# A change to a kernel

A Trainium2 kernel in Tile. Each change is traced through the code before it is run; then its result is given, and at the end why.

## The reference

~~~python
import numpy as np
import jax
import jax.numpy as jnp
def _softmax(x, axis=-1):
    return jax.nn.softmax(x, axis=axis)
def _gelu(x):
    return jax.nn.gelu(x, approximate=True)
def _silu(x):
    return jax.nn.silu(x)
def _sigmoid(x):
    return jax.nn.sigmoid(x)
def _layernorm(x, axis=-1, eps=1e-5):
    m = jnp.mean(x, axis=axis, keepdims=True)
    v = jnp.var(x, axis=axis, keepdims=True)
    return (x - m) / jnp.sqrt(v + eps)
def _scatter_add(tgt, idx, src, axis=0):
    return tgt.at[idx].add(src)
def _segment_sum(src, seg, n):
    return jax.ops.segment_sum(src, seg, n)
kernel_name = 'mk_adj_preln_d1_adj_1024_bb4573'
def setup_inputs(seed: int = 0):
    np.random.seed(seed)
    _w = jnp.asarray
    def _rec_inputs():
        import jax
        import jax.numpy as jnp
        _gk = jax.random.key(seed)
        x = -0.0002928 + 1 * jax.random.normal(jax.random.fold_in(_gk, 1), (2708, 1024), jnp.float32)
        _a = jax.random.bernoulli(jax.random.fold_in(_gk, 2), 0.0014771, (2708, 2708))
        _af = _a.astype(jnp.float32)
        adj = _af
        return x, adj
    x, adj = _rec_inputs()
    def _L0_gnn_setup():
        import jax, jax.numpy as jnp
        import numpy as np
        import math
        SENT_DIM = 1024
        N_SENT = 4096
        key = jax.random.key(seed)
        ks = jax.random.split(key, 8)
        D = SENT_DIM
        s = 1.0 / math.sqrt(D)
        return {'sent_embed': jax.random.normal(ks[0], (N_SENT, D), dtype=jnp.float32), 'adj_tensor': jax.random.randint(ks[1], (N_SENT, N_SENT), 0, 2).astype(jnp.float32), 'W_q': jax.random.uniform(ks[2], (D, D), jnp.float32, -s, s), 'b_q': jax.random.uniform(ks[3], (D,), jnp.float32, -s, s), 'W_k': jax.random.uniform(ks[4], (D, D), jnp.float32, -s, s), 'b_k': jax.random.uniform(ks[5], (D,), jnp.float32, -s, s), 'W_v': jax.random.uniform(ks[6], (D, D), jnp.float32, -s, s), 'b_v': jax.random.uniform(ks[7], (D,), jnp.float32, -s, s)}
    _L0_gnn_all = _L0_gnn_setup()
    _L0_gnn_in = {k: v for k, v in _L0_gnn_all.items() if k in ('W_q', 'b_q', 'W_k', 'b_k', 'W_v', 'b_v', )}
    del _L0_gnn_all
    return {
        "x": x,
        "adj": adj,
        "L0_gnn_W_q": _L0_gnn_in["W_q"],
        "L0_gnn_b_q": _L0_gnn_in["b_q"],
        "L0_gnn_W_k": _L0_gnn_in["W_k"],
        "L0_gnn_b_k": _L0_gnn_in["b_k"],
        "L0_gnn_W_v": _L0_gnn_in["W_v"],
        "L0_gnn_b_v": _L0_gnn_in["b_v"],
    }
def reference(x, adj, L0_gnn_W_q, L0_gnn_b_q, L0_gnn_W_k, L0_gnn_b_k, L0_gnn_W_v, L0_gnn_b_v):
    import jax
    import jax.numpy as jnp
    def _L0_gnn_ref(sent_embed, adj_tensor, W_q, b_q, W_k, b_k, W_v, b_v):
        import jax, jax.numpy as jnp
        import numpy as np
        import math
        SENT_DIM = 1024
        N_SENT = 4096
        q = sent_embed @ W_q.T + b_q
        k = sent_embed @ W_k.T + b_k
        v = sent_embed @ W_v.T + b_v
        scale = 1.0 / math.sqrt(sent_embed.shape[-1])
        z = scale * (q @ k.T)
        spare_z = z * adj_tensor
        spare_z = jnp.where(spare_z == 0.0, jnp.asarray(-10000.0, spare_z.dtype), spare_z)
        attn = jax.nn.softmax(spare_z, axis=1)
        out = attn @ v
        return jax.nn.relu(out)
    h = jnp.maximum(_layernorm(x, axis=-1), 0.0)
    x = x + _L0_gnn_ref(h, adj, L0_gnn_W_q, L0_gnn_b_q, L0_gnn_W_k, L0_gnn_b_k, L0_gnn_W_v, L0_gnn_b_v)
    return x
~~~

## The kernel

This version passes the check below. Parts that the changes do not touch are left out, as marked.

~~~python
import math
from contextlib import ExitStack, nullcontext
import concourse.bass as bass
import concourse.tile as tile
from concourse import mybir
from concourse.masks import make_identity
from concourse._compat import with_exitstack
from concourse.expressions import smin
FT = mybir.dt.float32
U32 = mybir.dt.uint32
I32 = mybir.dt.int32
U16 = mybir.dt.uint16
AF = mybir.ActivationFunctionType
ALU = mybir.AluOpType
AX = mybir.AxisListType
P = 128
NB = 512
WQ = 1
EPS = 1e-5
MASKED = -10000.0
SLOTS = 16
PARTS = 4
RATE = 0.0014771
TW = 18
ROWS = 7
HIGH = 11
EMPTY = (8, 20)
EARLY = 9
SINGLE = 7
NONE = 1e-30
FAR = 20.0
WIDE = 8
def slot_counts(n, count):
    nodes = 2708
    pmf = [math.comb(nodes, k) * RATE**k * (1 - RATE) ** (nodes - k) for k in range(SLOTS + 1)]
    counts = []
    for t in range(count):
        k = 1
        while k < SLOTS:
            above = max(0.0, 1.0 - sum(pmf[: k + 1]))
            if n * above < 0.01 if t == 0 else n * above + 4 * math.sqrt(n * above * (1 - above)) <= t * P:
# ... lines 42 to 58 left out
):
    nc = tc.nc
    N, D = x.shape
    DC = D // P
    NH = D // NB
    scale = 1.0 / math.sqrt(D)
    tiles = [(t, min(P, N - t)) for t in range(0, N, P)]
    NT = len(tiles)
    FULL = N // P
    REST = N - FULL * P
    assert REST
    K = slot_counts(EARLY * P, EARLY) + slot_counts(N - EARLY * P, FULL - EARLY) + [0]
    PW = N // PARTS
# ... lines 72 to 74 left out
    const = ctx.enter_context(tc.tile_pool(name="const", bufs=1, side="left"))
    dram = ctx.enter_context(tc.tile_pool(name="dram", bufs=1, space=bass.MemoryType.DRAM))
    psum = ctx.enter_context(tc.tile_pool(name="psum", bufs=4, space=bass.MemoryType.PSUM))
    h_dram = dram.tile([N, D], FT, name="h_dram")
    q_dram = dram.tile([EARLY * P, D], FT, name="q_dram")
    q_late = dram.tile([(FULL - EARLY) * P, D], FT, name="q_late")
    u_dram = dram.tile([FULL * P, D], FT, name="u_dram")
    m_dram = dram.tile([2, 2, P, 4, NB], FT, name="m_dram")
    tv_dram = dram.tile([4, P, 4, NB], FT, name="tv_dram")
    c_dram = dram.tile([1, D], FT, name="c_dram")
    bp_dram = dram.tile([1, D], FT, name="bp_dram")
    parts = [(0, EARLY), (EARLY, NT)]
    tab_dram = dram.tile([N, TW], FT, name="tab_dram")
    tail_dram = dram.tile([1, D], FT, name="tail_dram")
    ident = const.tile([P, P], FT, name="ident")
    make_identity(nc, ident)
    eps = const.tile([P, 1], FT, name="eps")
    nc.gpsimd.memset(eps, EPS)
    ones = const.tile([P, P], FT, name="ones")
    nc.gpsimd.memset(ones, 1.0)
    before = const.tile([P, P], FT, name="before")
    nc.gpsimd.affine_select(before, ones, pattern=[[1, P]], compare_op=ALU.is_ge, fill=0.0,
                            base=-1, channel_multiplier=-1)
    bq_sb = const.tile([P, DC], FT, name="bq_sb")
    bk_sb = const.tile([P, DC], FT, name="bk_sb")
    bp_sb = const.tile([P, D], FT, name="bp_sb")
    bb_sb = const.tile([P, 1], FT, name="bb_sb")
    hsum = const.tile([P, D], FT, name="hsum")
    nc.gpsimd.memset(hsum, 0.0)
    keys = const.tile([P, NT, SLOTS], FT, name="keys")
    valid = keys
    nc.vector.memset(keys, 0.0)
    total = const.tile([P, NT], FT, name="total")
    nc.vector.memset(total, 0.0)
    tab = const.tile([P, NT, TW], FT, name="tab")
    ptab = tab
    deg = const.tile([P, NT], FT, name="deg")
    bad = const.tile([P, NT], FT, name="bad")
    cap = const.tile([P, NT], FT, name="cap")
    past = const.tile([P, NT], FT, name="past")
    zall = const.tile([P, NT, SLOTS], FT, name="zall")
    nc.vector.memset(zall, 1.0)
    some_edge = const.tile([P, NT], FT, name="some_edge")
# ... lines 118 to 120 left out
    large = const.tile([P, 2], FT, name="large")
    pos_i = const.tile([P, NT], U32, name="pos_i")
    rows_i = const.tile([P, NT], I32, name="rows_i")
# ... lines 124 to 128 left out
    ND = SLOTS + 2
    down_i = const.tile([P, ND], I32, name="down_i")
    nc.gpsimd.iota(down_i, pattern=[[-1, ND]], base=SLOTS, channel_multiplier=0)
    down = const.tile([P, ND], FT, name="down")
# ... lines 133 to 142 left out
    many = const.tile([P, 1], FT, name="many")
    flag = const.tile([P, 1], I32, name="flag")
    first_i = const.tile([P, PARTS, 8], I32, name="first_i")
    nc.gpsimd.iota(first_i, pattern=[[-PW, PARTS], [0, 8]], base=N, channel_multiplier=0)
    first = const.tile([P, PARTS, 8], FT, name="first")
    nc.vector.tensor_copy(first, first_i)
    ph = ExitStack()
    core = ph.enter_context(tc.tile_pool(name="core", bufs=1, side="right"))
    M = core.tile([P, 2, 2, 4, NB], FT, name="M")
    work = ph.enter_context(tc.tile_pool(name="work", bufs=3, side="right"))
    stat = ph.enter_context(tc.tile_pool(name="stat", bufs=4, side="right"))
    search = ExitStack()
    edge = search.enter_context(tc.tile_pool(name="edge", bufs=1, side="right"))
    adj_sb = []
    for i in range(3):
        adj_sb.append(edge.tile([P, PARTS, PW + 8], FT, name=f"adj{i}"))
        nc.vector.memset(adj_sb[i][:, :, PW:], 1.0)
    def row_tile(name):
        return work.tile([P, D], FT, tag="row", name=name, bufs=ROWS)
    def stats(group):
        G = len(group)
        mv = stat.tile([P, 4, 2], FT, tag="mv", name="mv")
        if tiles[group[-1]][1] < P:
            nc.vector.memset(mv, 1.0)
        xs = []
        for i, t in enumerate(group):
            t0, n = tiles[t]
            xt = row_tile(f"x_{t}")
            nc.sync.dma_start(xt[:n], x[t0:t0 + n, :])
            st = stat.tile([P, NH, 6], FT, tag="st", name="st")
            for s in range(NH):
                nc.vector.bn_stats(st[:n, s, :], xt[:n, s * NB:(s + 1) * NB])
            nc.vector.bn_aggr(mv[:n, i, :], st[:n].rearrange("p s k -> p (s k)"))
            xs.append(xt)
        normed.append((group, xs, mv))
    def root():
        group, xs, mv = normed.pop()
        G = len(group)
        mean, var = mv[:, :G, 0], mv[:, :G, 1]
        r = stat.tile([P, 5, 4], FT, tag="r", name="r")
# ... lines 183 to 188 left out
        nc.vector.scalar_tensor_tensor(r[:, 4, :G], mean, -1.0, r[:, 3, :G], op0=ALU.mult, op1=ALU.mult)
        normed.append((group, xs, r))
    def apply():
        group, xs, r = normed.pop(0)
        for i, t in enumerate(group):
            t0, n = tiles[t]
            xt = xs[i]
            nc.scalar.activation(xt[:n], xt[:n], AF.Relu, bias=r[:n, 4, i:i + 1], scale=r[:n, 3, i:i + 1])
            nc.gpsimd.dma_start(h_dram[t0:t0 + n, :], xt[:n])
            nc.vector.tensor_add(hsum[:n], hsum[:n], xt[:n])
    normed, adj_loads = [], []
    def follow(steps):
        for step in steps.split():
            if step == "a":
                apply()
            elif step == "r":
                root()
            elif step[0] == "s":
                lo, hi = step[1:].split("-")
                stats(range(int(lo), int(hi) + 1))
            else:
                adj_loads.append(edges(int(step[1:])))
    def edges(t):
# ... lines 212 to 214 left out
        sized = edge.tile([P, PARTS, PW], mybir.dt.uint8, tag="sized", name="sized")
        nc.scalar.activation(sized[:n], a[:n, :, :PW], AF.Abs, accum_out=total[:n, t:t + 1])
        at = stat.tile([P, PARTS, 8], U32, tag="at", name="at")
        for g in range(PARTS):
            nc.vector.max_index(at[:n, g, :], ones[:n, 0:8], a[:n, g, :])
        cand = stat.tile([P, PARTS, 8], FT, tag="cand", name="cand")
# ... lines 221 to 227 left out
    def half_turned(xt, s):
        pt = psum.tile([P, 4, P], FT, tag="tp", name="pt")
        for c in range(4):
            k = s * 4 + c
            nc.tensor.transpose(pt[:, c, :], xt[:, k * P:(k + 1) * P], ident)
        return pt
    def turned(xt, name):
        hT = work.tile([P, D], FT, tag="hT", name=f"T_{name}", bufs=2).rearrange("p (c q) -> p c q", q=P)
        for s in range(DC // 4):
            nc.scalar.copy(hT[:, s * 4:(s + 1) * 4, :], half_turned(xt, s))
        return hT
    def seeded(row):
        banks = []
        for h in range(NH):
            banks.append(psum.tile([P, NB], FT, tag="acc", name=f"ps{h}"))
            nc.scalar.copy(banks[h], row[:, h * NB:(h + 1) * NB])
        return banks
    def query(hT, banks, name, first=False, between=(), mid=None):
        q = work.tile([P, D], FT, tag="q", name=f"q_{name}", bufs=4)
        order = [(h, c) for h in range(NH) for c in range(DC)]
        if first:
            order.sort(key=lambda hc: hc[1] >= DC // 2)
        for h, c in order:
            if mid is not None and (h, c) == (1, 3):
                mid(mm)
            mm = nc.tensor.matmul(banks[h], hT[:, c, :], M[:, c // 4, h, c % 4, :], start=False,
                                  stop=(c == DC - 1), skip_group_check=True)
        for h in range(NH):
            if h < len(between):
                follow(between[h])
            nc.scalar.copy(q[:, h * NB:(h + 1) * NB], banks[h])
        return q
    ordered = ExitStack()
    ordered.enter_context(tc.manual_schedule(engines={mybir.EngineType.Activation}))
    with tc.tile_pool(name="w", bufs=1, side="left") as wp:
# ... lines 263 to 265 left out
        for o in range(DC):
            wq_sb.append(wp.tile([P, D], FT, name=f"wq{o}"))
            nc.sync.dma_start(wq_sb[o], wq_rows[o * P:(o + 1) * P, :])
            wk_sb.append(wp.tile([P, D], FT, name=f"wk{o}"))
            for part in (slice(0, NB), slice(NB, D)) if o == 0 else (slice(0, D),):
                nc.scalar.dma_start(wk_sb[o][:, part], wk_rows[o * P:(o + 1) * P, part])
        acc_c = work.tile([P, D], FT, tag="q", name="acc_c", bufs=4)
        acc_b = work.tile([P, D], FT, tag="q", name="acc_b", bufs=4)
# ... lines 274 to 282 left out
        bb = stat.tile([P, DC], FT, tag="bb", name="bb", bufs=1)
        bbs = stat.tile([P, 1], FT, tag="bbs", name="bbs", bufs=1)
# ... lines 285 to 287 left out
        def part_of_m(half, g, tag, between=None, behind=None):
            cols = slice(half * NB, (half + 1) * NB)
            acc = [psum.tile([P, NB], FT, tag=tag, name=f"ps_m{g}{i}") for i in range(4)]
            for o in range(DC):
                for i in range(4):
                    c1 = g * 4 + i
                    lhs = wq_sb[o].rearrange("o (p c) -> o c p", c=DC)[:, c1, :]
                    nc.tensor.matmul(acc[i], lhs, wk_sb[o][:, cols], start=(o == 0), stop=(o == DC - 1))
                if o == DC // 2 and between is not None:
                    between()
            for i in range(4):
                dst = M[:, g, :, i, :].rearrange("q j (c p) -> q j c p", p=P)
                pw = P // NH
                if i == 2 and behind is not None:
                    behind()
                nc.scalar.activation(dst[:, :, :, half * pw:(half + 1) * pw],
                                     acc[i].rearrange("q (p j c) -> q j c p", j=2, c=4), AF.Copy, scale=scale)
        follow("s0-3 e0 r e1 a")
        part_of_m(0, 0, "acc")
        follow("s4-7 e2")
        part_of_m(0, 1, "tp")
        c_sb = row_tile("c_sb")
        for acc_v, dst in ((acc_c, c_sb), (acc_b, bp_sb)):
            for half in range(NH):
                ps = psum.tile([P, NB], FT, tag="acc", name="ps_v")
                nc.tensor.matmul(ps, ones, acc_v[:, half * NB:(half + 1) * NB], start=True, stop=True)
                pw = P // NH
                nc.scalar.copy(dst.rearrange("q (c p) -> q c p", c=DC)[:, :, half * pw:(half + 1) * pw],
                               ps.rearrange("q (p c) -> q c p", c=DC))
        ps = psum.tile([P, NB], FT, tag="tp", name="ps_b")
        nc.tensor.matmul(ps[:, 0:1], ones, bbs, start=True, stop=True)
        nc.scalar.copy(bb_sb, ps[:, 0:1])
        nc.sync.dma_start(c_dram, c_sb[0:1, :])
        nc.sync.dma_start(bp_dram, bp_sb[0:1, :])
        junk = work.tile([P, D], mybir.dt.uint8, tag="junk", name="junk_c", bufs=1)
        nc.vector.scalar_tensor_tensor(junk, c_sb, 1.0, c_sb, op0=ALU.mult, op1=ALU.mult, accum_out=large[:, 0:1])
        nc.vector.tensor_mul(large[:, 1:2], bb_sb, bb_sb)
        nc.vector.tensor_scalar(large[:, 0:1], large[:, 0:1], 250000.0 / D, None, op0=ALU.is_gt)
        nc.vector.tensor_scalar(large[:, 1:2], large[:, 1:2], 10000.0, None, op0=ALU.is_gt)
        follow("r e3 a e4 s8-11 e5 r e6 a s12-13 e7 r e8 a")
        part_of_m(1, 0, "tp")
        h_e = {}
        for t in range(2):
            h_e[t] = row_tile(f"h_e{t}")
            nc.sync.dma_start(h_e[t], h_dram[t * P:(t + 1) * P, :])
        follow("s14-15 e9 r e10 a")
        hT = {}
        def turn_first():
            hT[0] = turned(h_e[0], "e0")
        banks = []
        part_of_m(1, 1, "acc", turn_first, lambda: banks.extend(seeded(bp_sb)))
    low = ExitStack()
    tp = low.enter_context(tc.tile_pool(name="tp", bufs=1, side="left", reuse_waits="tile"))
    T = tp.tile([P, 4, 4, NB], FT, name="T")
    half = low.enter_context(tc.tile_pool(name="half", bufs=1, side="left", reuse_waits="tile"))
    def small(name):
        return half.tile([P, NB], FT, tag="half", name=name, bufs=14)
    def ts_of_m(*which):
        flat = M.rearrange("p i j c w -> p i j (c w)")
        t = T.rearrange("p k c w -> p k (c w)")
        for k in which:
            a, b = ((flat[:, 0, 1], flat[:, 0, 0]), (flat[:, 1, 1], t[:, 0]), (flat[:, 1, 1], flat[:, 0, 1]),
                    (flat[:, 1, 0], t[:, 1]))[k]
            nc.vector.tensor_sub(t[:, k], a, b)
    def gather(dst, src, t, w, n, skip=False):
        off = bass.IndirectOffsetOnAxis(ap=ptab.bitcast(U32)[:n, t, w:w + 1], axis=0)
        if skip:
            return nc.gpsimd.indirect_dma_start(out=dst, out_offset=None, in_=src, in_offset=off,
                                                bounds_check=N - 1, oob_is_err=False)
        return nc.gpsimd.indirect_dma_start(out=dst, out_offset=None, in_=src, in_offset=off)
    q_pairs = [(t, t + 1) for t in range(SINGLE, EARLY, 2)] + [(t, t + 1) for t in range(FULL - 2, EARLY - 1, -2)]
    rows_of = {}
    def first_rows(n):
        rows_of[n + 1] = [row_tile(f"qr_{t}") for t in q_pairs[n + 1]]
        for t, row in zip(q_pairs[n + 1], rows_of[n + 1]):
            last = gather(row, h_dram[:, :], t, SLOTS, P)
        return last
    def tiles_of(lo, hi):
        return list(enumerate(tiles))[lo:hi]
    def put(lo, hi):
        puts = []
        for t, (t0, n) in tiles_of(lo, hi):
            put = nc.gpsimd.indirect_dma_start(
                out=tab_dram[:, :], out_offset=bass.IndirectOffsetOnAxis(ap=pos_i[:n, t:t + 1], axis=0),
                in_=tab[:n, t, :], in_offset=None)
            for other in puts:
                tc.declare_no_dep(put.ins, other.ins, reason="rows of a permutation")
# ... lines 375 to 380 left out
        for load in loads:
            for put in puts:
                tc.add_manual_dep(load.ins, put.ins.name,
# ... lines 384 to 386 left out
    def sort():
        s1 = row_tile("sort")
        s2 = work.tile([P, D], FT, tag="q", name="hot", bufs=4)
        found = s1[:, 0:NT * SLOTS].rearrange("p (t s) -> p t s", s=SLOTS)
        nc.vector.tensor_scalar(found, keys, 0.0, None, op0=ALU.is_gt)
        nc.vector.tensor_reduce(deg, found, AX.X, ALU.add)
        nc.vector.tensor_copy(tab[:, :, SLOTS + 1:SLOTS + 2], deg.unsqueeze(2))
        nc.vector.tensor_tensor(bad, deg, total, op=ALU.not_equal)
        nc.vector.tensor_sub(deg, deg, past)
        nc.vector.tensor_scalar_max(deg, deg, -1.0)
        W = ND * NT
        hot = s2[:, 0:W]
        for lo, hi in parts:
            n = hi - lo
            nc.vector.tensor_tensor(hot[:, ND * lo:ND * hi].rearrange("p (d t) -> p d t", d=ND),
                                    deg[:, lo:hi].unsqueeze(1).to_broadcast([P, ND, n]),
                                    down.unsqueeze(2).to_broadcast([P, ND, n]), op=ALU.is_equal)
        ps_in = psum.tile([P, NB], FT, tag="tp", name="ps_in")
        nc.tensor.matmul(ps_in[:, :W], before, hot, start=True, stop=True)
        ps_all = psum.tile([P, NB], FT, tag="tp", name="ps_all")
        nc.tensor.matmul(ps_all[:, :W], ones, hot, start=True, stop=True)
        nc.vector.tensor_scalar(tab.bitcast(U32)[:, :, 0:SLOTS], keys, -1.0, float(N), op0=ALU.mult, op1=ALU.add)
        cnt = s1[:, 0:W]
        nc.vector.tensor_copy(cnt, ps_all[:, :W])
        run = s1[:, W:2 * W]
        nc.vector.tensor_tensor_scan(run, cnt, cnt, 0.0, op0=ALU.add, op1=ALU.max)
        nc.vector.tensor_sub(run, run, cnt)
        nc.vector.tensor_add(run, run, ps_in[:, :W])
        nc.vector.tensor_mul(run, run, hot)
        for lo, hi in parts:
            nc.vector.tensor_reduce(deg[:, lo:hi], run[:, ND * lo:ND * hi].rearrange("p (d t) -> p t d", d=ND),
                                    AX.X, ALU.add)
        placed = nc.vector.tensor_copy(pos_i, deg)
        put(EARLY, NT)
        with tc.issue_after(first_rows(0).ins):
            loaded = put(0, EARLY)
        with tc.issue_after(loaded.ins):
            first_rows(1)
        return placed
    behind = []
    def blocks(xa, xb):
        ops = {}
        def held(name, bank):
            ops[name] = small(name).rearrange("p (c q) -> p c q", q=P)
            nc.scalar.copy(ops[name], bank)
        def put(name, a, b, op):
            ops[name] = small(name).rearrange("p (c q) -> p c q", q=P)
            behind.append(nc.vector.tensor_tensor(ops[name], a, b, op=op))
        def upper():
            held("a11", half_turned(xa, 0))
            held("a12", half_turned(xa, 1))
        def lower():
            held("a22", half_turned(xb, 1))
            a21 = half_turned(xb, 0)
            put("s1", ops["a22"], a21, ALU.add)
            put("s3", ops["a11"], a21, ALU.subtract)
            put("s2", ops["s1"], ops["a11"], ALU.subtract)
            put("s4", ops["a12"], ops["s2"], ALU.subtract)
        return ops, upper, lower
    work_between = (("e11 s16-17 e12", "r e13 a"), ("e14 s18-19 e15", "r e16 a"), ("e17 s20-21 e18", "r e19 a"),
                    ("e20 e21", ""))
    in_t = T.rearrange("p k (a c) w -> p k a (c w)", a=2)
    rows_h = list(h_e.values()) + [in_t[:, k, a, :] for k in (2, 1, 3) for a in range(2)][:SINGLE - 2]
    placed = []
    def sort_here(mm):
        with tc.issue_after(mm.ins):
            placed.append(sort())
    for t in range(SINGLE):
        if t + 2 < SINGLE:
            nc.sync.dma_start(rows_h[t + 2], h_dram[(t + 2) * P:(t + 3) * P, :])
        if t + 1 < SINGLE:
            hT[t + 1] = turned(rows_h[t + 1], f"e{t + 1}")
        ahead_banks = seeded(bp_sb) if t + 1 < SINGLE else None
        if t == SINGLE - 1:
            ops_of = {0: blocks(*rows_of.pop(0))}
            for part in ops_of[0][1:]:
                part()
        q = query(hT.pop(t), banks, f"e{t}", first=(t == 0), between=work_between[t] if t < 4 else (),
                  mid=sort_here if t == 4 else None)
        nc.scalar.dma_start(q_dram[t * P:(t + 1) * P, :], q)
        banks = ahead_banks
        if t == 3:
            search.close()
            att = ph.enter_context(tc.tile_pool(name="att", bufs=1, side="right", reuse_waits="tile"))
            slots = []
            for i in range(HIGH):
                slots.append(att.tile([P, D], FT, name=f"g{i}"))
            for c in range(4):
                for k, (i, j) in enumerate(((0, 0), (0, 1), (1, 1), (1, 0))):
                    nc.sync.dma_start(slots[2 * c + k // 2][:, k % 2 * NB:(k % 2 + 1) * NB], wv[j][:, i * 4 + c, :])
            for i in range(8, HIGH):
                nc.gpsimd.memset(slots[i], 0.0)
        if t == 5:
            rows_of[0] = [row_tile(f"h_e{k}") for k in range(SINGLE, EARLY)]
            for k, row in enumerate(rows_of[0], SINGLE):
                nc.sync.dma_start(row, h_dram[k * P:(k + 1) * P, :])
            nc.sync.dma_start(m_dram[0, 1], M[:, 0, 1])
    assert len(adj_loads) == NT and not normed
    ordered.close()
    with tc.issue_after(placed[0].ins):
        ts_of_m(0, 2, 1, 3)
        for c in range(4):
            b11, b12 = slots[2 * c][:, :NB], slots[2 * c][:, NB:]
            b22, b21 = slots[2 * c + 1][:, :NB], slots[2 * c + 1][:, NB:]
# ... lines 491 to 493 left out
            nc.vector.tensor_sub(b21, b21, b22)
            for k, r in enumerate((b11, b22, b12, b21)):
                nc.sync.dma_start(tv_dram[k][:, c, :], r)
    nc.vector.tensor_sub(bp_sb[:, NB:], bp_sb[:, NB:], bp_sb[:, :NB])
    free = slots + [M.rearrange("p i j (a c) w -> p i j a (c w)", a=2)[:, 0, 1, a, :] for a in range(2)]
    wanted, g_of, tq = [], {}, {}
    def scatter(y, t, n):
        nc.gpsimd.indirect_dma_start(
            out=out, out_offset=bass.IndirectOffsetOnAxis(ap=ptab.bitcast(U32)[:n, t, SLOTS:SLOTS + 1], axis=0),
            in_=y[:n], in_offset=None)
    def fetch(t):
        assert t in formed
        tq[t] = work.tile([P, D], FT, tag="hT", name=f"pq_{t}", bufs=2)
        if t < EARLY:
            gather(tq[t], q_dram[:, :], t, SLOTS, P)
        else:
            nc.gpsimd.dma_start(tq[t], q_late[(t - EARLY) * P:(t - EARLY + 1) * P, :])
        g_of[t] = []
        wanted.extend((t, s) for s in range(K[t]))
    def fill():
        while wanted and free:
            t, s = wanted.pop(0)
            g = free.pop(0)
            gather(g, h_dram[:, :], t, s, P, skip=True)
            g_of[t].append(g)
    def chained(step):
        with tc.issue_after(chain[-1].ins):
            chain.append(step())
    def scores(t, then):
        k = K[t]
        at[t] = list(range(k))
        for s in range(k):
            fill()
            junk = work.tile([P, D], mybir.dt.uint8, tag="junk", name="junk2", bufs=1)
            chained(lambda: nc.vector.scalar_tensor_tensor(
                junk, g_of[t][s], 1.0, tq[t], op0=ALU.mult, op1=ALU.mult, accum_out=zall[:, t, s:s + 1]))
            if s < k - WIDE:
                free.append(g_of[t][s])
            yield 1.3
        tq.pop(t)
        if k > WIDE:
            g_of[t] = g_of[t][k - WIDE:]
            wanted.extend((t, s) for s in range(k - WIDE))
            at[t] = list(range(k - WIDE, k)) + list(range(k - WIDE))
        if then is not None:
            fetch(then)
        fill()
        w = stat.tile([P, SLOTS + 1], FT, tag="w", name=f"w_{t}")
        if t not in EMPTY:
            nc.scalar.activation(w[:, :k], zall[:, t, 0:k], AF.Exp)
        ws[t] = w
    def weights(t):
        k = K[t]
        z, ok = zall[:, t, 0:k], valid[:, t, 0:k]
        w = ws.pop(t)
        m = stat.tile([P, 4], FT, tag="m", name=f"m_{t}")
        coef = stat.tile([P, SLOTS], FT, tag="coef", name="coef")
        u = row_tile(f"u_{t}")
        if t in EMPTY:
            nc.vector.memset(w[:, 0:1], MASKED)
            nc.vector.tensor_scalar(coef[:, :k], ok, -1.0, -MASKED, op0=ALU.add, op1=ALU.mult)
            nc.vector.tensor_mul(w[:, 1:1 + k], z, ok)
            nc.vector.tensor_add(w[:, 1:1 + k], w[:, 1:1 + k], coef[:, :k])
            nc.vector.tensor_reduce(m[:, 0:1], w[:, 0:1 + k], AX.X, ALU.max, negate=True)
            nc.scalar.activation(w[:, 0:1 + k], w[:, 0:1 + k], AF.Exp, bias=m[:, 0:1], accum_out=m[:, 1:2])
            nc.vector.scalar_tensor_tensor(m[:, 2:3], w[:, 0:1], float(N - 1 - k), m[:, 1:2], op0=ALU.mult, op1=ALU.add)
# ... lines 560 to 571 left out
    def sums(t):
        u, coef = us.pop(t)
        for s in range(0 if t in EMPTY else 1, K[t]):
            fill()
            chained(lambda: nc.vector.scalar_tensor_tensor(
                u, g_of[t][s], coef[:, at[t][s]:at[t][s] + 1], u, op0=ALU.mult, op1=ALU.add))
            free.append(g_of[t][s])
            yield 1.3
        fill()
        g_of.pop(t)
        if near(t):
            held[t] = u
        else:
            nc.gpsimd.dma_start(u_dram[t * P:(t + 1) * P, :], u)
        done.add(t)
    def attention(order):
        fetch(order[0])
        with tc.issue_after(chain[-1].ins):
            for lo, hi in parts:
                nc.vector.tensor_scalar(valid[:, lo:hi], ptab.bitcast(U32)[:, lo:hi, 0:SLOTS], float(N) - 0.5, NONE,
                                        op0=ALU.is_lt, op1=ALU.max)
        after = order[1:] + [None, None]
        yield from scores(order[0], after[0])
        for i, t in enumerate(order):
            nxt = after[i]
            ahead = nxt is not None and K[t] + K[nxt] <= HIGH + 1
            part = scores(nxt, after[i + 1]) if nxt is not None else iter(())
            if ahead:
                for _ in range(2):
                    yield next(part, 0.0)
            weights(t)
            yield 0.6
            if ahead:
                yield from part
            yield from sums(t)
            yield from part
    done, held, at, ws, us = set(), {}, {}, {}, {}
    formed = set()
    order = [7, 6, 5, 4, 20, 19, 8, 18, 17, 3, 16, 15, 2, 14, 13, 12, 11, 0, 9, 1, 10]
    assert sorted(order) == list(range(FULL))
    chain = [behind[-1]]
    stream = attention(order)
    spent, now = [0.0], [0]
    def near(t):
        return any(t in unit[1:] for unit in units[:now[0] + 3] if unit[0] == "o")
    def advance(us):
        spent[0] -= us
        while spent[0] < 0:
            step = next(stream, None)
            if step is None:
                break
            spent[0] += step
    def add_block(bank, a, b, last=True):
        for c in range(4):
            nc.tensor.matmul(bank, a[:, c, :], b[:, c, :], start=False, stop=(c == 3), skip_group_check=True)
    def banks_for(row):
        return_ = []
        for h in range(NH):
            return_.append(psum.tile([P, NB], FT, tag="acc", name=f"ps{h}"))
            nc.scalar.copy(return_[h], row[:, h * NB:(h + 1) * NB])
        return return_
    def multiply(ops, banks, results, after, pause):
        X, Z = banks
        add_block(X, ops["a11"], M[:, 0, 0])
        Y = psum.tile([P, NB], FT, tag="acc", name="psy")
# ... lines 637 to 643 left out
        u2 = small("u2")
# ... lines 645 to 657 left out
        after(6)
    lo, hi = slice(0, NB), slice(NB, D)
    def q_results(ta, tb):
        qa = work.tile([P, D], FT, tag="q", name=f"q_{ta}", bufs=4)
        qb = work.tile([P, D], FT, tag="q", name=f"q_{tb}", bufs=4)
        def store(q, t):
            dst = q_dram[t * P:(t + 1) * P, :] if t < EARLY else q_late[(t - EARLY) * P:(t - EARLY + 1) * P, :]
            nc.sync.dma_start(dst, q)
            formed.add(t)
            if t == EARLY - 1:
                formed.update(range(EARLY))
        def c11(X):
            nc.scalar.copy(qa[:, lo], X)
        def c22(Y, p5):
            nc.vector.tensor_add(qb[:, hi], Y, p5)
        def c12(Z, u2):
            nc.vector.tensor_add(qa[:, hi], Z, u2)
            store(qa, ta)
        def c21(Y):
            nc.scalar.copy(qb[:, lo], Y)
            store(qb, tb)
        return c11, c22, c12, c21
    def add_x(y, t, n=P):
        off = bass.IndirectOffsetOnAxis(ap=ptab.bitcast(U32)[:n, t, SLOTS:SLOTS + 1], axis=0)
        nc.gpsimd.indirect_dma_start(out=y[:n], out_offset=None, in_=x, in_offset=off, compute_op=ALU.add)
    def o_results(ta, tb):
        ya = work.tile([P, D], FT, tag="q", name=f"y_{ta}", bufs=4)
        yb = work.tile([P, D], FT, tag="q", name=f"y_{tb}", bufs=4)
        def c11(X):
            nc.scalar.activation(ya[:, lo], X, AF.Relu)
        def c22(Y, p5):
            nc.vector.tensor_add(p5, Y, p5)
            nc.scalar.activation(yb[:, hi], p5, AF.Relu)
        def c12(Z, u2):
            nc.vector.tensor_add(u2, Z, u2)
            nc.scalar.activation(ya[:, hi], u2, AF.Relu)
            if ta == NT - 2:
                nc.sync.dma_start(tail_dram, ya[P - 1:, :])
            add_x(ya, ta)
            sent.append((ya, ta))
        def c21(Y):
            nc.scalar.activation(yb[:, lo], Y, AF.Relu)
            add_x(yb, tb)
            sent.append((yb, tb))
        return c11, c22, c12, c21
    sent = []
    def send(keep=0):
        while len(sent) > keep:
            y, t = sent.pop(0)
            scatter(y, t, P)
    def tail(t):
        n = tiles[t][1]
        y = work.tile([P, D], FT, tag="q", name=f"y_{t}", bufs=4)
        nc.sync.dma_start(y[:n], tail_dram.to_broadcast([n, D]))
        add_x(y, t, n)
        scatter(y, t, n)
    def of_wv(i, j):
        return wv[j][:, i * 4:(i + 1) * 4, :]
    o_pairs = [(order[i], order[i + 1]) for i in range(0, FULL - 1, 2)]
    alone = order[-1]
    units = [("q",) + p for p in q_pairs] + [("o",) + p for p in o_pairs]
    def load_rows(unit):
        kind, *pair = unit
        rows = []
        for t in pair:
            if t in held:
                rows.append(held.pop(t))
                continue
            rows.append(row_tile(f"{kind}r_{t}"))
            if kind == "q":
                gather(rows[-1], h_dram[:, :], t, SLOTS, P)
            else:
                assert t in done, (t, done)
                nc.sync.dma_start(rows[-1], u_dram[t * P:(t + 1) * P, :])
        return rows
    banks_of = {0: banks_for(bp_sb)}
    for h in range(NH):
        ps_h = psum.tile([P, NB], FT, tag="tp", name="ps_h")
        nc.tensor.matmul(ps_h, ones, hsum[:, h * NB:(h + 1) * NB], start=True, stop=True)
        nc.scalar.copy(hsum[:, h * NB:(h + 1) * NB], ps_h)
    last_q = len(q_pairs) - 1
    for n, unit in enumerate(units):
        kind, ta, tb = unit
        now[0] = n
        if 1 <= n <= 3:
            i, j = ((0, 0), (1, 0), (1, 1))[n - 1]
            nc.sync.dma_start(m_dram[i, j], M[:, i, j])
        share = (17.0 if kind == "q" else 18.0) / 7
        nxt = units[n + 1] if n + 1 < len(units) else None
        results = (q_results if kind == "q" else o_results)(ta, tb)
        def after(i):
            if i in (2, 5):
                send()
            if n:
                advance(share)
            if nxt is not None:
                if i == (0 if n else 4):
                    ops_of[n + 1] = blocks(*rows_of.pop(n + 1))
                    ops_of[n + 1][1]()
                if i == (2 if n else 5):
                    ops_of[n + 1][2]()
                if i == 3:
                    banks_of[n + 1] = banks_for(bp_sb)
                if i == 4 and n and n + 2 < len(units):
                    while units[n + 2][0] == "o" and not done.issuperset(units[n + 2][1:]):
                        advance(1.0)
                    rows_of[n + 2] = load_rows(units[n + 2])
            if n == last_q - 1 and i == 4:
                nc.sync.dma_start(bp_sb, bv.to_broadcast([P, D]))
                nc.vector.tensor_sub(bp_sb[:, NB:], bp_sb[:, NB:], bp_sb[:, :NB])
            for k, at in enumerate(((0, 0), (0, 2), (0, 4), (0, 6), (1, 0), (1, 2), (1, 3))):
                if (n - last_q, i) == at:
                    place, src = ((M[:, 0, 0], of_wv(0, 0)), (T[:, 0], tv_dram[0]), (T[:, 1], tv_dram[1]),
                                  (M[:, 1, 0], of_wv(1, 0)), (T[:, 2], tv_dram[2]), (M[:, 1, 1], of_wv(1, 1)),
                                  (T[:, 3], tv_dram[3]))[k]
                    nc.sync.dma_start(place, src)
# ... lines 774 to 777 left out
    zs = work.tile([P, D], FT, tag="hT", name="zs", bufs=2)
# ... lines 779 to 792 left out
    ps_f = psum.tile([P, NB], FT, tag="tp", name="ps_f")
    nc.tensor.matmul(ps_f[:, 0:1], ones, many, start=True, stop=True)
    nc.vector.tensor_copy(flag, ps_f[:, 0:1])
    y = work.tile([P, D], FT, tag="q", name="y_alone", bufs=4)
# ... lines 797 to 800 left out
    X, Z = banks_for(bp_sb)
# ... lines 802 to 814 left out
    with tc.If(some > 0):
        with tc.tile_pool(name="big", bufs=1, side="right") as big, tc.tile_pool(
            name="gen", bufs=1, side="right"
        ) as gen:
            hT = big.tile([P, DC, N], FT, name="hT_all")
            wv_sb = [big.tile([P, DC, NB], FT, name=f"wv{h}") for h in range(NH)]
            for h in range(NH):
                nc.sync.dma_start(wv_sb[h], wv[h])
            c_sb = big.tile([P, D], FT, name="c_all")
            nc.sync.dma_start(c_sb, c_dram.to_broadcast([P, D]))
            bv_sb = big.tile([P, D], FT, name="bv_all")
            nc.sync.dma_start(bp_sb, bp_dram.to_broadcast([P, D]))
            nc.sync.dma_start(bv_sb, bv.to_broadcast([P, D]))
            for t, (t0, n) in enumerate(tiles):
                ht = gen.tile([P, D], FT, tag="ht", name="g_h")
                nc.sync.dma_start(ht[:n], h_dram[t0:t0 + n, :])
                for s in range(DC // 4):
                    pt = psum.tile([P, 4, P], FT, tag="tp", name="g_pt")
# ... lines 833 to 836 left out
            with tc.For_i(0, NT) as i:
                r0 = nc.snap(smin(i * P, N - P))
                rows = bass.ds(r0, P)
                ht = gen.tile([P, D], FT, tag="ht", name="g_hr")
                nc.sync.dma_start(ht, h_dram[rows, :])
                qT = gen.tile([P, DC, P], FT, tag="qT", name="g_qT")
                for k in range(DC):
                    pt = psum.tile([P, 4, P], FT, tag="tp", name="g_ph")
                    nc.tensor.transpose(pt[:, 0, :], ht[:, k * P:(k + 1) * P], ident)
                    nc.vector.tensor_copy(qT[:, k, :], pt[:, 0, :])
                q = gen.tile([P, D + 1], FT, tag="q", name="g_q")
                junk = gen.tile([P, D], FT, tag="junk", name="g_junk")
# ... lines 849 to 851 left out
                aq = [psum.tile([P, NB], FT, tag="acc", name=f"g_q{h}") for h in range(NH)]
                for c in range(DC):
                    mc = gen.tile([P, D], FT, tag="ht", name="g_m")
# ... lines 855 to 862 left out
                xr = gen.tile([P, D], FT, tag="xr", name="g_x")
                nc.sync.dma_start(xr, x[rows, :])
                s_ = gen.tile([P, N], FT, tag="s", name="g_s")
                nc.sync.dma_start(s_, adj[rows, :])
                m = gen.tile([P, 4], FT, tag="m", name="g_m")
                qT = gen.tile([P, DC, P], FT, tag="qT", name="g_qT")
                for k in range(DC):
                    pt = psum.tile([P, 4, P], FT, tag="tp", name="g_pq")
                    nc.tensor.transpose(pt[:, 0, :], q[:, k * P:(k + 1) * P], ident)
                    nc.vector.tensor_copy(qT[:, k, :], pt[:, 0, :])
                for b0 in range(0, N, NB):
                    w = min(NB, N - b0)
                    ps = psum.tile([P, NB], FT, tag="acc", name="g_ps")
# ... lines 876 to 879 left out
                    pen = gen.tile([P, NB], FT, tag="pen", name="g_pen")
# ... lines 881 to 885 left out
                pT = gen.tile([P, NT, P], FT, tag="pT", name="g_pT")
                for kc, (k0, kn) in enumerate(tiles):
                    pt = psum.tile([P, 4, P], FT, tag="tp", name="g_pp")
                    nc.tensor.transpose(pt[:kn, 0, :], s_[:, k0:k0 + kn], ident)
                    nc.vector.tensor_copy(pT[:kn, kc, :], pt[:kn, 0, :])
                au = [psum.tile([P, NB], FT, tag="acc", name=f"g_u{h}") for h in range(NH)]
                for kc, (k0, kn) in enumerate(tiles):
                    hk = gen.tile([P, D], FT, tag="ht", name="g_hk")
# ... lines 894 to 897 left out
                u = gen.tile([P, D + 1], FT, tag="q", name="g_uu")
                for h in range(NH):
                    nc.vector.tensor_copy(u[:, h * NB:(h + 1) * NB], au[h])
                for k in range(DC):
                    pt = psum.tile([P, 4, P], FT, tag="tp", name="g_pu")
                    nc.tensor.transpose(pt[:, 0, :], u[:, k * P:(k + 1) * P], ident)
                    nc.vector.tensor_copy(qT[:, k, :], pt[:, 0, :])
                y = gen.tile([P, D], FT, tag="junk", name="g_y")
                for h in range(NH):
                    cols = slice(h * NB, (h + 1) * NB)
                    ps = psum.tile([P, NB], FT, tag="acc", name="g_po")
# ... lines 909 to 915 left out
    def weight(w, cols):
        w = np.asarray(w).T
        d, e = w.shape
        return w.reshape(d // P, P, e // cols, cols).transpose(2, 1, 0, 3)
    def column(b):
        return np.asarray(b).reshape(-1, P).T
# ... lines 922 to 932 left out
def kernel(**inputs):
# ... lines 934 to 940 left out
    for name, a in _layouts(inputs).items():
        a = _np.ascontiguousarray(a)
        arrays[f"in_{name}_dram"] = a
        args.append(nc.dram_tensor(f"in_{name}_dram", a.shape, _mybir.dt.from_np(a.dtype), kind="ExternalInput").ap())
    out = nc.dram_tensor("out_0_dram", inputs["x"].shape, FT, kind="ExternalOutput").ap()
# ... lines 946 to 950 left out
~~~

## The check

Each version is built for the chip and then run in the instruction-level simulator with its race detector on. The run must end, and the outputs must be finite and agree with the reference within bounds. A version can fail by a data race, a semaphore race, a deadlock, NaN or inf, wrong values, a read of memory that it has not written, or a refusal by the build. The simulator fills memory that was never written with NaN and refuses most reads of bytes that still belong to an earlier tile. Tile gives a tile its slot at its first write; tiles of one tag take their slots in the order in which the code first writes them, while other ready work may be reordered; a deadlock over slots is found when the kernel is built.

## Change 1, to the kernel above

~~~diff
--- before.py
+++ after.py
@@ -24,9 +24,8 @@
 TW = 18
 ROWS = 7
 HIGH = 11
-EMPTY = (8, 20)
-EARLY = 9
-SINGLE = 7
+EMPTY = (6, 20)
+EARLY = 7
 NONE = 1e-30
 FAR = 20.0
 WIDE = 8
@@ -167,7 +166,10 @@
         xs = []
         for i, t in enumerate(group):
             t0, n = tiles[t]
-            xt = row_tile(f"x_{t}")
+            if t in (6, 7, 12, 13):
+                xt = work.tile([P, D], FT, tag="q", name=f"x_{t}", bufs=4)
+            else:
+                xt = row_tile(f"x_{t}")
             nc.sync.dma_start(xt[:n], x[t0:t0 + n, :])
             st = stat.tile([P, NH, 6], FT, tag="st", name="st")
             for s in range(NH):
@@ -195,7 +197,8 @@
             xt = xs[i]
             nc.scalar.activation(xt[:n], xt[:n], AF.Relu, bias=r[:n, 4, i:i + 1], scale=r[:n, 3, i:i + 1])
             nc.gpsimd.dma_start(h_dram[t0:t0 + n, :], xt[:n])
-            nc.vector.tensor_add(hsum[:n], hsum[:n], xt[:n])
+            if t < EARLY:
+                nc.vector.tensor_add(hsum[:n], hsum[:n], xt[:n])
     normed, adj_loads = [], []
     def follow(steps):
         for step in steps.split():
@@ -247,15 +250,18 @@
         order = [(h, c) for h in range(NH) for c in range(DC)]
         if first:
             order.sort(key=lambda hc: hc[1] >= DC // 2)
+        def evict(h):
+            if h < len(between):
+                follow(between[h])
+            nc.scalar.copy(q[:, h * NB:(h + 1) * NB], banks[h])
         for h, c in order:
             if mid is not None and (h, c) == (1, 3):
+                evict(0)
                 mid(mm)
             mm = nc.tensor.matmul(banks[h], hT[:, c, :], M[:, c // 4, h, c % 4, :], start=False,
                                   stop=(c == DC - 1), skip_group_check=True)
-        for h in range(NH):
-            if h < len(between):
-                follow(between[h])
-            nc.scalar.copy(q[:, h * NB:(h + 1) * NB], banks[h])
+        for h in range(NH) if mid is None else (1,):
+            evict(h)
         return q
     ordered = ExitStack()
     ordered.enter_context(tc.manual_schedule(engines={mybir.EngineType.Activation}))
@@ -302,9 +308,9 @@
                     behind()
                 nc.scalar.activation(dst[:, :, :, half * pw:(half + 1) * pw],
                                      acc[i].rearrange("q (p j c) -> q j c p", j=2, c=4), AF.Copy, scale=scale)
-        follow("s0-3 e0 r e1 a")
+        follow("s0-3 r e0 a e1")
         part_of_m(0, 0, "acc")
-        follow("s4-7 e2")
+        follow("s4-7 r e2 a e3")
         part_of_m(0, 1, "tp")
         c_sb = row_tile("c_sb")
         for acc_v, dst in ((acc_c, c_sb), (acc_b, bp_sb)):
@@ -324,7 +330,7 @@
         nc.vector.tensor_mul(large[:, 1:2], bb_sb, bb_sb)
         nc.vector.tensor_scalar(large[:, 0:1], large[:, 0:1], 250000.0 / D, None, op0=ALU.is_gt)
         nc.vector.tensor_scalar(large[:, 1:2], large[:, 1:2], 10000.0, None, op0=ALU.is_gt)
-        follow("r e3 a e4 s8-11 e5 r e6 a s12-13 e7 r e8 a")
+        follow("s8-11 r e4 a e5 s12-13 e6 r e7 a e8")
         part_of_m(1, 0, "tp")
         h_e = {}
         for t in range(2):
@@ -355,12 +361,11 @@
             return nc.gpsimd.indirect_dma_start(out=dst, out_offset=None, in_=src, in_offset=off,
                                                 bounds_check=N - 1, oob_is_err=False)
         return nc.gpsimd.indirect_dma_start(out=dst, out_offset=None, in_=src, in_offset=off)
-    q_pairs = [(t, t + 1) for t in range(SINGLE, EARLY, 2)] + [(t, t + 1) for t in range(FULL - 2, EARLY - 1, -2)]
     rows_of = {}
     def first_rows(n):
-        rows_of[n + 1] = [row_tile(f"qr_{t}") for t in q_pairs[n + 1]]
-        for t, row in zip(q_pairs[n + 1], rows_of[n + 1]):
-            last = gather(row, h_dram[:, :], t, SLOTS, P)
+        rows_of[n] = [row_tile(f"qr_{t}") for t in (EARLY + 2 * n, EARLY + 2 * n + 1)]
+        for k, row in enumerate(rows_of[n]):
+            last = gather(row, h_dram[:, :], EARLY + 2 * n + k, SLOTS, P)
         return last
     def tiles_of(lo, hi):
         return list(enumerate(tiles))[lo:hi]
@@ -446,21 +451,17 @@
     work_between = (("e11 s16-17 e12", "r e13 a"), ("e14 s18-19 e15", "r e16 a"), ("e17 s20-21 e18", "r e19 a"),
                     ("e20 e21", ""))
     in_t = T.rearrange("p k (a c) w -> p k a (c w)", a=2)
-    rows_h = list(h_e.values()) + [in_t[:, k, a, :] for k in (2, 1, 3) for a in range(2)][:SINGLE - 2]
+    rows_h = list(h_e.values()) + [in_t[:, k, a, :] for k in (2, 1, 3) for a in range(2)][:EARLY - 2]
     placed = []
     def sort_here(mm):
         with tc.issue_after(mm.ins):
             placed.append(sort())
-    for t in range(SINGLE):
-        if t + 2 < SINGLE:
+    for t in range(EARLY):
+        if t + 2 < EARLY:
             nc.sync.dma_start(rows_h[t + 2], h_dram[(t + 2) * P:(t + 3) * P, :])
-        if t + 1 < SINGLE:
+        if t + 1 < EARLY:
             hT[t + 1] = turned(rows_h[t + 1], f"e{t + 1}")
-        ahead_banks = seeded(bp_sb) if t + 1 < SINGLE else None
-        if t == SINGLE - 1:
-            ops_of = {0: blocks(*rows_of.pop(0))}
-            for part in ops_of[0][1:]:
-                part()
+        ahead_banks = seeded(bp_sb) if t + 1 < EARLY else None
         q = query(hT.pop(t), banks, f"e{t}", first=(t == 0), between=work_between[t] if t < 4 else (),
                   mid=sort_here if t == 4 else None)
         nc.scalar.dma_start(q_dram[t * P:(t + 1) * P, :], q)
@@ -477,14 +478,11 @@
             for i in range(8, HIGH):
                 nc.gpsimd.memset(slots[i], 0.0)
         if t == 5:
-            rows_of[0] = [row_tile(f"h_e{k}") for k in range(SINGLE, EARLY)]
-            for k, row in enumerate(rows_of[0], SINGLE):
-                nc.sync.dma_start(row, h_dram[k * P:(k + 1) * P, :])
             nc.sync.dma_start(m_dram[0, 1], M[:, 0, 1])
     assert len(adj_loads) == NT and not normed
     ordered.close()
     with tc.issue_after(placed[0].ins):
-        ts_of_m(0, 2, 1, 3)
+        ts_of_m(0, 2, 1)
         for c in range(4):
             b11, b12 = slots[2 * c][:, :NB], slots[2 * c][:, NB:]
             b22, b21 = slots[2 * c + 1][:, :NB], slots[2 * c + 1][:, NB:]
@@ -494,6 +492,7 @@
             nc.vector.tensor_sub(b21, b21, b22)
             for k, r in enumerate((b11, b22, b12, b21)):
                 nc.sync.dma_start(tv_dram[k][:, c, :], r)
+        ts_of_m(3)
     nc.vector.tensor_sub(bp_sb[:, NB:], bp_sb[:, NB:], bp_sb[:, :NB])
     free = slots + [M.rearrange("p i j (a c) w -> p i j a (c w)", a=2)[:, 0, 1, a, :] for a in range(2)]
     wanted, g_of, tq = [], {}, {}
@@ -550,6 +549,7 @@
         coef = stat.tile([P, SLOTS], FT, tag="coef", name="coef")
         u = row_tile(f"u_{t}")
         if t in EMPTY:
+            assert summed
             nc.vector.memset(w[:, 0:1], MASKED)
             nc.vector.tensor_scalar(coef[:, :k], ok, -1.0, -MASKED, op0=ALU.add, op1=ALU.mult)
             nc.vector.tensor_mul(w[:, 1:1 + k], z, ok)
@@ -590,6 +590,8 @@
             for lo, hi in parts:
                 nc.vector.tensor_scalar(valid[:, lo:hi], ptab.bitcast(U32)[:, lo:hi, 0:SLOTS], float(N) - 0.5, NONE,
                                         op0=ALU.is_lt, op1=ALU.max)
+        fill()
+        yield 0.0
         after = order[1:] + [None, None]
         yield from scores(order[0], after[0])
         for i, t in enumerate(order):
@@ -606,10 +608,10 @@
             yield from sums(t)
             yield from part
     done, held, at, ws, us = set(), {}, {}, {}, {}
-    formed = set()
-    order = [7, 6, 5, 4, 20, 19, 8, 18, 17, 3, 16, 15, 2, 14, 13, 12, 11, 0, 9, 1, 10]
+    formed = set(range(EARLY))
+    order = [5, 4, 3, 0, 2, 1, 7, 8, 9, 10, 11, 12, 13, 14, 15, 6, 16, 17, 20, 18, 19]
     assert sorted(order) == list(range(FULL))
-    chain = [behind[-1]]
+    chain = [placed[0]]
     stream = attention(order)
     spent, now = [0.0], [0]
     def near(t):
@@ -661,17 +663,14 @@
         qa = work.tile([P, D], FT, tag="q", name=f"q_{ta}", bufs=4)
         qb = work.tile([P, D], FT, tag="q", name=f"q_{tb}", bufs=4)
         def store(q, t):
-            dst = q_dram[t * P:(t + 1) * P, :] if t < EARLY else q_late[(t - EARLY) * P:(t - EARLY + 1) * P, :]
-            nc.sync.dma_start(dst, q)
+            nc.sync.dma_start(q_late[(t - EARLY) * P:(t - EARLY + 1) * P, :], q)
             formed.add(t)
-            if t == EARLY - 1:
-                formed.update(range(EARLY))
         def c11(X):
             nc.scalar.copy(qa[:, lo], X)
         def c22(Y, p5):
             nc.vector.tensor_add(qb[:, hi], Y, p5)
         def c12(Z, u2):
-            nc.vector.tensor_add(qa[:, hi], Z, u2)
+            behind.append(nc.vector.tensor_add(qa[:, hi], Z, u2))
             store(qa, ta)
         def c21(Y):
             nc.scalar.copy(qb[:, lo], Y)
@@ -713,6 +712,7 @@
         scatter(y, t, n)
     def of_wv(i, j):
         return wv[j][:, i * 4:(i + 1) * 4, :]
+    q_pairs = [(t, t + 1) for t in range(EARLY, FULL, 2)]
     o_pairs = [(order[i], order[i + 1]) for i in range(0, FULL - 1, 2)]
     alone = order[-1]
     units = [("q",) + p for p in q_pairs] + [("o",) + p for p in o_pairs]
@@ -731,34 +731,59 @@
                 nc.sync.dma_start(rows[-1], u_dram[t * P:(t + 1) * P, :])
         return rows
     banks_of = {0: banks_for(bp_sb)}
-    for h in range(NH):
-        ps_h = psum.tile([P, NB], FT, tag="tp", name="ps_h")
-        nc.tensor.matmul(ps_h, ones, hsum[:, h * NB:(h + 1) * NB], start=True, stop=True)
-        nc.scalar.copy(hsum[:, h * NB:(h + 1) * NB], ps_h)
     last_q = len(q_pairs) - 1
+    summed = []
+    def sum_rows(rows, n=P):
+        with tc.issue_after(behind[-1].ins):
+            for row in rows:
+                nc.vector.tensor_add(hsum[:n], hsum[:n], row[:n])
+    def all_rows():
+        for h in range(NH):
+            ps_h = psum.tile([P, NB], FT, tag="tp", name="ps_h")
+            nc.tensor.matmul(ps_h, ones, hsum[:, h * NB:(h + 1) * NB], start=True, stop=True)
+            nc.scalar.copy(hsum[:, h * NB:(h + 1) * NB], ps_h)
+        summed.append(True)
+    ops_of = {0: blocks(*rows_of[0])}
+    for part in ops_of[0][1:]:
+        part()
+    sum_rows(rows_of.pop(0))
+    chain.append(behind[-1])
     for n, unit in enumerate(units):
         kind, ta, tb = unit
         now[0] = n
         if 1 <= n <= 3:
             i, j = ((0, 0), (1, 0), (1, 1))[n - 1]
             nc.sync.dma_start(m_dram[i, j], M[:, i, j])
-        share = (17.0 if kind == "q" else 18.0) / 7
+        share = (18.0 if kind == "q" else 17.0) / 7
         nxt = units[n + 1] if n + 1 < len(units) else None
         results = (q_results if kind == "q" else o_results)(ta, tb)
         def after(i):
             if i in (2, 5):
                 send()
-            if n:
+            if n == 0 and i == 2:
+                next(stream)
+            if n == 0 and i == 6:
+                chain.append(behind[-1])
+            if n or i > 5:
                 advance(share)
             if nxt is not None:
-                if i == (0 if n else 4):
-                    ops_of[n + 1] = blocks(*rows_of.pop(n + 1))
+                if i == (0 if n else 3):
+                    ops_of[n + 1] = blocks(*rows_of[n + 1])
                     ops_of[n + 1][1]()
                 if i == (2 if n else 5):
                     ops_of[n + 1][2]()
+                    rows = rows_of.pop(n + 1)
+                    if nxt[0] == "q":
+                        sum_rows(rows)
+                    if n == last_q - 1:
+                        all_rows()
                 if i == 3:
                     banks_of[n + 1] = banks_for(bp_sb)
-                if i == 4 and n and n + 2 < len(units):
+                if i == 4 and n == 1:
+                    rest = row_tile("h_rest")
+                    gather(rest[:REST], h_dram[:, :], FULL, SLOTS, REST)
+                    sum_rows([rest], REST)
+                if i == 4 and n + 2 < len(units):
                     while units[n + 2][0] == "o" and not done.issuperset(units[n + 2][1:]):
                         advance(1.0)
                     rows_of[n + 2] = load_rows(units[n + 2])
~~~

### Trace

1. The hunks, in order.
 - Constants: `EARLY` 9→7, `EMPTY` (6, 20), `SINGLE` gone. This touches K, the `q_dram`/`q_late` shapes and `parts`.
 - `stats`: x_6, x_7, x_12, x_13 move to tag "q" (4 slots).
 - `apply`: hsum adds only t < 7.
 - `query`: `evict(0)` before `mid`.
 - `follow` strings reordered.
 - `first_rows`: tiles 7,8 and 9,10.
 - Early loop: seven singles, no `blocks` inside.
 - `ts_of_m(3)` later.
 - `weights`: `assert summed`.
 - `attention`: an extra `fill(); yield 0.0`.
 - New `formed`, `order`, `chain`; `store` always to `q_late`; `behind` grows in c12.
 - `q_pairs` moved.
 - `sum_rows`/`all_rows`; new conditions in `after`.

2. Are removed or moved names still read? `SINGLE` is gone from every printed use. `first_rows` no longer reads `q_pairs`, which is now defined before `units`. `summed` is assigned before the loop that first advances `stream`. `ops_of` is assigned before the loop. No name is missing in the printed lines.

3. Shapes. `q_dram` is [896, D], and the seven singles write rows 0..895. `fetch(t)` for t < 7 gathers by node number. `sort` places each part of `parts` in its own position range, so tiles 0..6 hold only nodes 0..895. `q_late` is [1792, D]; tile 20 writes rows 1664..1791. W = 18*22 = 396, below one bank's 512 columns. All indices stay inside.

4. K by hand, degree about Poisson(4). Early, n = 896: about [15, 7, 5, 5, 4, 3, 2]. Late, n = 1812: about [15, 8, 6, 6, 5, 5, 4, 4, 4, 3, 3, 3, 2, 2], then 0. Nodes of degree 0: about 16 early, all inside tile 6; about 33 late, 20 in tile 21 and the rest in tile 20. `EMPTY = (6, 20)` fits. `ta == NT - 2` needs tile 20 first in its pair: order[18], order[19] = 20, 18, so ta = 20. The call of `tail` is in left-out lines and is not guessed at.

5. Is hsum still the sum of all rows of h? Tiles 0..6 are added in `apply`. `sum_rows(rows_of.pop(0))` adds 7, 8. At n = 0, i == 5 comes pair (9, 10); at n = 1..5, i == 2 come pairs (11, 12) .. (19, 20), since `nxt[0] == "q"` holds up to n + 1 = 6. At n = 1, i == 4 `rest` adds tile 21's 20 rows. The late tiles are a permutation of nodes 896..2707, so each node is counted once. `all_rows` runs at n = 5 (last_q = 6) after that pair. The sum is complete before the ones-matmul.

6. `rest`: `gather(rest[:REST], ..., FULL, SLOTS, REST)` writes 20 partitions; `sum_rows([rest], REST)` reads the same 20. Its index column is used in the same form by `add_x` of the tail. Nothing unwritten is read.

7. Does `assert summed` hold for tile 6? Tile costs are about 1.3K + 0.6 + 1.3(K-1). Before tile 6 stand fifteen tiles with K summing to 96, about 239 units. Up to n = 5, i = 2 the stream has received 2.6 + 72 + 7.7, about 82. The forced `advance` for o units starts at n = 5, i = 4, after `all_rows`. Tile 20 comes later still. The assert holds by a wide margin.

8. `assert t in formed`: 0..6 are there from the start. `fetch(7)` comes at the end of `scores(1)`, after about 90 units, and pair (7, 8) is stored in unit 0. Tile 20 is stored in unit 6, about 110, and fetched after 239. Pair (9, 10) likewise precedes. Holds.

9. Gather slots: 11 + 2 = 13. Ahead pairs have K[t] + K[nxt] <= 12; the largest are tiles 2 and 1 (5+7) and 9 and 10 (6+6). Tile 0 with 15 is not ahead of anything: scores frees seven, keeps eight, refetches; `free` holds five, and sums returns slots as it goes. `g_of[t][s]` exists at each use. The early `fill()` merely issues the three gathers of tile 5. A gather into M[:, 0, 1] overwrites what `ts_of_m(0, 2, 1)` and the m_dram store read; those come earlier in code and Tile orders write after read. `ts_of_m(3)` reads only M[:, 1, 0] and T[:, 1], neither in `free`. The order is kept.

10. Rows tag, 7 slots. Start: x_0..x_5, c_sb, then x_8 waits for x_0, already applied and stored. Later: "sort", qr_7, qr_8, qr_9, qr_10, then at n = 0, i == 4 tiles 11 and 12: seven. qr_7/8 are released by the transposes and by `sum_rows`, which is issued before. In middle trips two rows for n+1, two for n+2, `rest` and one or two u tiles are at most seven. In the o phase `near` holds only tiles up to unit n + 2, so two held, two rows and one or two u. At n = 8, i == 4 tiles 7, 8 need about 156 units against 140; the `while` advances until done, and both go straight to `load_rows`. No cycle appears.

11. Tag "q", 4 slots: acc_c, acc_b, x_6, x_7. x_12 and x_13 need two of these slots free; the last reads of acc_c and acc_b (ps_v matmuls) stand before `s12-13`; their ACT evictions also stand before it in the manually ordered ACT. At t = 4, q_e4 is first written in `evict(0)`, before "hot"; "hot" needs an older q whose store is already issued. Nothing in that chain needs the sort. No deadlock shown.

12. ACT order: "s0-3 r e0 a e1", "s4-7 r e2 a e3", then groups 8-11, 12-13, 14-15. Each `r` pops the only pending group and each `a` the same one. Edges run 0..21 once each, so `len(adj_loads) == NT` stands.

13. `evict(0)` at (1, 3): order is all eight c of h = 0, then h = 1, so banks[0] is finished. PE continues into banks[1], another tile and so another bank. The Trainium skill's PSUM page puts collisions at bank and quadrant, and these banks differ. `for h in ... (1,)` evicts the other half; `between` is empty at t = 4.

14. `blocks` for unit 0 now sits after the loop: rows_of[0] was gathered in `sort`, "tp" banks are four, seven "half" slots of 14. At n = 0 the next a11/a12 come at i == 3 rather than 4, later than i == 0 in every other unit. `all_rows` adds two "tp" tiles that need only DVE adds issued behind `behind[-1]`, whose inputs precede. `chain` entries are all earlier DVE instructions, so their edges point backwards.

15. bp_sb: `banks_for` at n = 5, i == 3 uses the query bias before the reload at i == 4; unit 6 at i == 3 then takes bv. Unit count is 7 + 10 = 17, as before.

16. Weighing. The riskiest new access is hsum, summed from gathered sorted rows; it is closed by `sum_rows` over pairs 7..20 plus `rest` before `all_rows`, and by `assert summed`. What remains is the unseen `tail` and `alone` code with the new order, and slot cycles. The forecast is that this version passes.

Verdict before the run: it passes the check (chance of passing: 77 in 100).

### Result

The version passed the check. It also gave the right result on a Trainium2 chip.

## Why change 1 passed

A near version produced NaN or inf:

~~~text
NonfiniteError: tail_dram_72 has 20480 nan elements, 100%
~~~

From that version to this one (the hunks that bear on the fault; 9 others are left out):

~~~diff
--- before.py
+++ after.py
@@ -605,5 +610,5 @@
     done, held, at, ws, us = set(), {}, {}, {}, {}
     formed = set(range(EARLY))
-    order = [5, 4, 3, 0, 2, 1, 7, 8, 9, 10, 11, 12, 13, 14, 15, 6, 16, 17, 18, 20, 19]
+    order = [5, 4, 3, 0, 2, 1, 7, 8, 9, 10, 11, 12, 13, 14, 15, 6, 16, 17, 20, 18, 19]
     assert sorted(order) == list(range(FULL))
     chain = [placed[0]]
~~~

The fragile place is the seed for the rows without edges. `tail` fills tile 21 from `tail_dram`, and the only printed write of it stands in `c12` of `o_results`: `if ta == NT - 2: nc.sync.dma_start(tail_dram, ya[P - 1:, :])`. NT is 22, so tile 20 must be the first of its pair.

In the passing `order`, positions 18 and 19 are 20 and 18. The last o pair is (20, 18), `ta` is 20, and row 127 of its relu output is stored before `add_x(ya, ta)` adds x. `alone` is 19.

The near version ends in 17, 18, 20, 19. Its last pair is (18, 20), so `ta` is 18 and 20 is only `tb`. No pair satisfies the test and the store is never emitted. `tail` still reads `tail_dram.to_broadcast([n, D])` with n = 20 and D = 1024, which is 20480 elements, the number in the message, 100% NaN. The simulator's NaN fill of unwritten memory gives that value. The rule comes from the code and the check's description. No hunk of change 1 names `tail_dram`; the 9 left-out hunks between the near version and this one are not printed. The kernel before the change had pair (20, 19), again with 20 first.

The trace in hindsight. Step 4 decided it: it read `ta == NT - 2` and recounted positions 18 and 19 as 20, 18. Step 16 ranked hsum as riskiest instead; the near run broke on the tail row.

Step 8 has one wrong figure: "after about 90 units". With step 4's K, fetch(7) comes after 39 scores, five weights and 23 sums: 50.7 + 3 + 29.9 = 83.6. Pair (7, 8) is still stored long before, in unit 0.

Step 4's K, and steps 7 to 10 built on it, rest on `slot_counts`, of which only the first lines are printed. The call of `tail` is left out too. The pass settles the slot-cycle doubts of steps 10 and 11 for this build, and the chip result was also right.

To carry over. When a processing order is permuted, check every test on a position in it, such as `ta == NT - 2`: if a buffer's only write hangs on one element being first of its pair, recount the pairs and confirm that the write is still emitted.
